# A change to a kernel

A Trainium2 kernel in raw Bass. Each change is traced through the code before it is run; then its result is given, and at the end why.

## The inputs

From the reference program:

~~~python
kernel_name = 'mk_gnn_preln_d2_gnn_r8_1206c7'
~~~

The reference program's inputs, by name, type and shape:

~~~text
x: float32 [12500, 256]
src: int32 [200000]
dst: int32 [200000]
edge_attr_16: float32 [200000, 16]
edge_attr_4: float32 [200000, 4]
L0_gnn_W_up0: float32 [64, 64]
L0_gnn_W_up1: float32 [64, 64]
L0_gnn_M1: float32 [16, 64]
L0_gnn_M2: float32 [64, 64]
L0_gnn_M3: float32 [64, 64]
L0_gnn_M4: float32 [64, 256]
L0_gnn_W_lin0: float32 [64, 64]
L0_gnn_W_lin1: float32 [64, 64]
L0_gnn_Wsc0: float32 [64, 64]
L0_gnn_Wsc1: float32 [64, 64]
L0_gnn_Wc0: float32 [64, 5]
L0_gnn_Wc1: float32 [64, 4]
L0_gnn_WB0: float32 [64, 64]
L0_gnn_WB1: float32 [64, 64]
L0_gnn_gamma0: float32 [64]
L0_gnn_beta0: float32 [64]
L0_gnn_gamma1: float32 [64]
L1_gnn_W1: float32 [256, 256]
L1_gnn_al1: float32 [4, 64]
L1_gnn_ar1: float32 [4, 64]
L1_gnn_b1: float32 [256]
L1_gnn_W2: float32 [256, 256]
L1_gnn_al2: float32 [4, 64]
L1_gnn_ar2: float32 [4, 64]
L1_gnn_b2: float32 [256]
~~~

## The kernel

This version passes the check below. Parts that the changes do not touch are left out, as marked.

~~~python
from contextlib import ExitStack
import numpy as np
import concourse.bass as bass
from concourse import mybir
F32, I32, BF16 = mybir.dt.float32, mybir.dt.int32, mybir.dt.bfloat16
ALU, ACT = mybir.AluOpType, mybir.ActivationFunctionType
X = mybir.AxisListType.X
P = 128
N, E, C, H, HID, R = 12500, 200000, 64, 4, 64, 16
D = 4 * C
NT = -(-N // P)
NP_ = NT * P
# ... lines 13 to 16 left out
SBT = 32
SB = -(-E // (SBT * P))
T = SB * SBT
EP = T * P
TG = 14
TP = T // TG
CH = EP // P
GR = D + 2 * H
FR = D + H
SPARE = 4
# ... lines 27 to 30 left out
class Signal:
    def __init__(self, sem, per=1, inc=1, ahead=0):
        self.sem, self.per, self.inc, self.base = sem, per, inc, ahead * per * inc
    def at(self, i, k=None, back=0):
        k = (self.per if k is None else k) - back * self.per
        return i * (self.per * self.inc) + (self.base + k * self.inc)
class Count:
    def __init__(self, sem):
        self.sem, self.n = sem, 0
    def up(self, ins):
        ins.then_inc(self.sem, 1)
        self.n += 1
        return self.n
def bc(ap, dim, shape):
    return ap.unsqueeze(dim).to_broadcast(shape)
def col(ap, n):
    return bass.IndirectOffsetOnAxis(ap=ap[:, n:n + 1], axis=0)
# ... lines 48 to 53 left out
def program(nc, a, out):
    q = Shared()
    q.a, q.out, q.sems = a, out, []
    top = ExitStack()
    with top:
# ... lines 59 to 62 left out
        def sb(ctx, name, shape, dt=F32):
            return ctx.enter_context(nc.sbuf_tensor(unique(name), shape, dt))
        def pb(ctx, name, shape, dt=F32):
            return ctx.enter_context(nc.psum_tensor(unique(name), shape, dt))
        def sem(name):
            q.sems.append(nc.alloc_semaphore(name=unique(name)))
            return q.sems[-1]
        def dram(name, shape, dt=F32):
            return nc.dram_tensor(name, shape, dt, kind="Internal").ap()
        q.sb, q.pb, q.sem = sb, pb, sem
        q.table0 = dram("table0", (NP_, D))
        q.table1 = dram("table1", (NP_, FR))
        q.hT_d = dram("hT_d", (P, 2, NP_))
        q.oT_d = dram("oT_d", (NQUAD, P, 4, 2 * P))
        q.x1_d = dram("x1_d", (NP_, D))
        q.er_d = dram("er_d", (NP_, H))
        q.sums0_x = dram("sums0", (4 * P + EP, D))
        q.sums0 = q.sums0_x[4 * P:, :]
        q.spare = 4 * P * D
        q.sums1 = dram("sums1", (EP, GR))
# ... lines 83 to 89 stand in the diff
        q.lastpos = sb(top, "lastpos", [P, T])
        q.whole = sb(top, "whole", [P, T])
        q.start_f = sb(top, "start_f", [P, SB, P], BF16)
        q.start_b = sb(top, "start_b", [P, SB, P], BF16)
        q.samep = sb(top, "samep", [P, CH])
        q.chunk_node = sb(top, "chunk_node", [P, 1], I32)
        q.head_idx = sb(top, "head_idx", [TP, TG], I32)
        q.fix_idx = sb(top, "fix_idx", [TP, TG], I32)
        q.node_id = sb(top, "node_id", [P, P], I32)
        q.cut_idx = sb(top, "cut_idx", [P, P], I32)
        q.cut_f = sb(top, "cut_f", [P, P])
        q.upto = sb(top, "upto", [P, P])
        q.row_idx = sb(top, "row_idx", [P, P], I32)
        q.first_idx = sb(top, "first_idx", [P, P], I32)
# ... lines 104 to 110 stand in the diff
        layer0_edges(nc, q)
        cleared(nc, q)
        stitch(nc, q, q.sums0, D, "s0")
        layer0_update(nc, q)
        layer0_norm_and_gat_nodes(nc, q)
        cleared(nc, q)
        for n in (1, 2):
# ... lines 118 to 122 left out
def structure(nc, q):
    a, sb, pb = q.a, q.sb, q.pb
    line = a["dst_line"]
    with ExitStack() as c:
        ii = sb(c, "ii", [P, P], I32)
        d, dp, dn = (sb(c, n, [TP, TG, P], I32) for n in ("d", "dp", "dn"))
        same, pos, lp = (sb(c, n, [TP, TG, P]) for n in ("same", "pos", "lp"))
        wh, link, fi = (sb(c, n, [TP, TG]) for n in ("wh", "link", "fi"))
        fi_i = sb(c, "fi_i", [TP, TG], I32)
        hi_i, lo_i = (sb(c, n, [TP, TG], I32) for n in ("hi_i", "lo_i"))
        hi, lo = (sb(c, n, [TP, TG]) for n in ("hi", "lo"))
        oh = sb(c, "oh", [TP, 2, TG, P], BF16)
        cnt, cum, zero = (sb(c, n, [P, P]) for n in ("cnt", "cum", "zero"))
        m = [sb(c, f"m{k}", [P, SB, P], I32) for k in range(2)]
# ... lines 137 to 150 stand in the diff
        own = Count(q.sem("st_pool"))
        made = {}
        lay = [(src, dst, g0) for src, dst in ((lp, q.lastpos), (same, q.whole)) for g0 in range(0, TG, 4)]
        flat = lambda x: x[:, :, :].rearrange("p g e -> p (g e)")[:, ::-1]
        with nc.Block() as block:
            @block.gpsimd
            def _(eng):
                eng.iota(ii[:, :], pattern=[[1, P]], base=0, channel_multiplier=0).then_inc(s_io, 1)
                n = own.up(eng.memset(q.ident[:, :], 0.0))
                eng.wait_ge(own.sem, n)
                eng.affine_select(out=q.ident[:, :], in_=q.ident[:, :], compare_op=ALU.not_equal, fill=1.0, base=0,
                                  pattern=[[-1, P]], channel_multiplier=1).then_inc(s_id, 1)
                n = own.up(eng.memset(q.upper[:, :], 1.0))
                eng.wait_ge(own.sem, n)
                eng.affine_select(out=q.upper[:, :], in_=q.upper[:, :], compare_op=ALU.is_gt, fill=0.0, base=0,
                                  pattern=[[1, P]], channel_multiplier=-1).then_inc(s_up, 1)
                eng.iota(fi_i[:, :], pattern=[[TP * P, TG]], base=0, channel_multiplier=P).then_inc(s_fi, 1)
                eng.iota(q.node_id[:, :], pattern=[[P, P]], base=0, channel_multiplier=1).then_inc(s_nid, 1)
                eng.wait_ge(s_nid, 1)
            @block.vector
            def _(eng):
# ... lines 172 to 177 left out
                eng.wait_ge(s_d, 48)
# ... lines 179 to 193 left out
                    made["oh"] = dv.up(eng.tensor_tensor(oh[:, j, :, :], bc(v[:, :], 2, [TP, TG, P]),
                                                         bc(q.iota_f[:TP, :], 1, [TP, TG, P]), ALU.is_equal))
# ... lines 196 to 198 left out
                made["lp"] = n = dv.up(eng.tensor_tensor_scan(flat(lp), flat(same), flat(pos), 0.0, ALU.mult, ALU.add))
# ... lines 200 to 211 left out
                eng.tensor_copy(q.head_idx[:, :], fi[:, :])
                f = dv.up(eng.tensor_tensor(fi[:, :], fi[:, :], link[:, :], ALU.add))
                eng.wait_ge(dv.sem, k)
                made["cut"] = dv.up(eng.tensor_scalar(cum[:, :], cum[:, :], float(T - 1), None, ALU.min))
                eng.wait_ge(dv.sem, f)
                eng.tensor_copy(q.fix_idx[:, :], fi[:, :])
                made["whole"] = dv.up(eng.tensor_copy(same[:, :, :], bc(wh[:, :], 2, [TP, TG, P])))
# ... lines 219 to 240 stand in the diff
                    eng.wait_ge(s_lp, x + 1)
                    made["lay"].append(dv.up(eng.tensor_copy(
                        dst[:, g0 * TP:g1 * TP].rearrange("p (g t) -> p g t", t=TP), ps[x % 2][:, 0:g1 - g0, 0:TP])))
                eng.wait_ge(s_c, 32)
                eng.tensor_tensor(q.samep[:, :], c0[:, :], c1[:, :], ALU.is_equal)
                eng.tensor_copy(q.chunk_node[:, :], c0[:, 0:1])
                for x, mask in enumerate((q.start_f, q.start_b)):
                    if x == 0:
                        eng.wait_ge(s_m0, 64)
                    eng.wait_ge(s_m1, 64 * (x + 1))
# ... lines 251 to 257 left out
            def _(eng):
                view = lambda o: line[o:o + EP].rearrange("(g p e) -> p g e", p=TP, e=P)
                for x, o in ((dp, 0), (d, 1), (dn, 2)):
                    eng.dma_start(x[:, :, :], view(o)).then_inc(s_d, 16)
                for x, o in ((c0, 1), (c1, 0)):
                    eng.dma_start(x[:, :], line[o:o + EP].rearrange("(p e) -> p e", p=P)).then_inc(s_c, 16)
                mview = lambda o: line[o:o + EP].rearrange("(s t e) -> t s e", t=SBT, e=P)
                for h in range(H):
                    eng.dma_start(m[0][h * SBT:(h + 1) * SBT, :, :], mview(1)).then_inc(s_m0, 16)
                for h in range(H):
                    eng.dma_start(m[1][h * SBT:(h + 1) * SBT, :, :], mview(0)).then_inc(s_m1, 16)
                eng.wait_ge(dv.sem, made["z"])
                eng.dma_start(q.er_start.rearrange("(p e) h -> p (e h)", p=P), z[:, :]).then_inc(s_z, 16)
# ... lines 271 to 283 stand in the diff
                eng.wait_ge(dv.sem, made["oh"])
                for g in range(TG):
                    ins = eng.matmul(hist[:, :], oh[:, 0, g, :], oh[:, 1, g, :], start=g == 0, stop=g == TG - 1)
                ins.then_inc(s_hist, 1)
                eng.wait_ge(s_up, 1)
                eng.wait_ge(dv.sem, made["cum"])
                eng.matmul(pre[:, :], q.upper[:, :], cum[:, P - 1:P], start=True, stop=True).then_inc(s_pre, 1)
                eng.wait_ge(s_id, 1)
                eng.wait_ge(dv.sem, made["cut"])
                eng.transpose(hist[:, :], cum[:, :], q.ident[:, :]).then_inc(s_cumT, 1)
                for x, (src, dst, g0) in enumerate(lay):
                    eng.wait_ge(dv.sem, max(made["lp"] if src is lp else made["whole"], made["lay"][x - 2] if x > 1 else 0))
# ... lines 296 to 298 left out
def layer0_nodes(nc, q):
    a, sb, pb = q.a, q.sb, q.pb
    B = 3
    with ExitStack() as c:
# ... lines 303 to 305 left out
        st, mv, rs = (sb(c, n, [P, 2, 2, w]) for n, w in (("st", 6), ("mv", 2), ("rs", 1)))
# ... lines 307 to 309 left out
        up = [sb(c, f"up{b}", [P, 2, D]) for b in range(B)]
        pT = [pb(c, f"pT{b}", [P, 2, 2 * P]) for b in range(2)]
        pU = [pb(c, f"pU{b}", [P, 2, D]) for b in range(2)]
        s_wz, s_w = q.sem("n0_wz"), q.sem("n0_w")
        s_x, s_tab, s_hts = ([q.sem(f"n0_{n}{b}") for b in range(B)] for n in ("x", "tab", "hts"))
        s_end = [q.sem(f"n0_end{b}") for b in range(2)]
        s_mv, s_rs, s_z, s_le, s_pT, s_h, s_pU, s_up = (q.sem("n0_" + n) for n in ("mv", "rs", "z", "le", "pT", "h", "pU", "up"))
        dv = Count(q.sem("n0_dv"))
        xin = a["x"].rearrange("(i k p) d -> i p k d", k=2, p=P)
        table = q.table0.rearrange("(i k p) d -> i p k d", k=2, p=P)
        with nc.Block() as block:
            @block.sync
            def _(eng):
                for i in range(B):
                    eng.dma_start(x[i][:, :, :], xin[i, :, :, :]).then_inc(s_x[i], 16)
                eng.wait_ge(s_wz, 1)
                for j in range(2):
                    for h in range(2):
                        eng.dma_start(wup[h * C:(h + 1) * C, j, h * C:(h + 1) * C],
                                      a[f"L0_gnn_W_up{min(2 * j + h, 1)}"]).then_inc(s_w, 16)
                for i in range(NPAIR + 1):
                    if i < NPAIR:
                        eng.wait_ge(s_h, i + 1)
                        eng.dma_start(q.hT_d[:, :, i * 2 * P:(i + 1) * 2 * P], hT[i % B][:, :, :]).then_inc(s_hts[i % B], 16)
                        if i + B < NPAIR:
                            eng.wait_ge(s_z, i + 1)
# ... lines 336 to 352 left out
            def _(eng):
                eng.memset(wup[:, :, :], 0.0).then_inc(s_wz, 1)
                def stats(i):
                    eng.wait_ge(s_x[i % B], 16 * (i // B + 1))
                    if i > 1:
                        eng.wait_ge(s_z, i - 1)
# ... lines 359 to 365 left out
                for i in range(NPAIR):
# ... lines 367 to 377 left out
                    ins.then_inc(s_z, 1)
# ... lines 379 to 384 left out
            def _(eng):
                eng.wait_ge(s_w, 64)
                for i in range(NPAIR + 1):
                    if i < NPAIR:
                        eng.wait_ge(s_z, i + 1)
# ... lines 390 to 406 left out
            def _(eng):
                def root(i):
                    eng.wait_ge(s_mv, i + 1)
                    eng.activation(rs[:, i % 2, :, :], mv[:, i % 2, :, 1:2], ACT.Sqrt, bias=q.eps_c[:, 0:1]).then_inc(s_rs, 1)
                root(0)
                for i in range(NPAIR + 1):
                    if i + 1 < NPAIR:
                        if i > 0:
                            eng.wait_ge(s_z, i)
                        root(i + 1)
                    if i < NPAIR:
# ... lines 418 to 421 left out
                        eng.activation(hT[i % B][:, :, :], pT[i % 2][:, :, :], ACT.Relu).then_inc(s_h, 1)
                    if i > 0:
# ... lines 424 to 427 left out
                        eng.activation(up[p % B][:, :, :], pU[p % 2][:, :, :], ACT.Copy).then_inc(s_up, 1)
def node_edges(nc, q):
    sb, pb = q.sb, q.pb
    with ExitStack() as c:
# ... lines 432 to 434 left out
        s_cut, s_cutT, s_cum, s_out, s_in, s_made, s_T = (q.sem("ne_" + n) for n in ("cut", "cutT", "cum", "out", "in", "made", "T"))
        dv = Count(q.sem("ne_dv"))
# ... lines 437 to 466 left out
                eng.dma_start(line(1), cum[:, :]).then_inc(s_out, 16)
                eng.dma_start(q.behind_d[0:1], non[0, 0:1]).then_inc(s_out, 16)
                eng.wait_ge(s_out, 32)
                eng.dma_start(beg[:, :], line(0)).then_inc(s_in, 16)
def layer0_edges(nc, q):
    a, sb, pb = q.a, q.sb, q.pb
    B = 4
# ... lines 474 to 520 stand in the diff
            body(SB - 1, True)
        with nc.Block() as block:
            @block.sync
            def _(eng):
                for s in s_st:
# ... lines 526 to 576 stand in the diff
            def _(eng):
                def body(i, last):
                    for g in range(B):
                        eng.wait_ge(s_ix[g].sem, s_ix[g].at(i))
                        eng.wait_ge(s_msg.sem, s_msg.at(i, 2 * g + 2, back=1))
                        eng.nop(nofuse=True)
                        for j in range(8):
                            eng.indirect_dma_start(out=gb[:, g, j, :, :].rearrange("p a c -> p (a c)"), out_offset=None,
                                                   in_=q.table0[:, :],
                                                   in_offset=bass.IndirectOffsetOnAxis(ap=ix[:, g, j:j + 1], axis=0)).then_inc(s_g[g].sem, 16)
                over(eng, body)
            @block.tensor
            def _(eng):
                eng.sem_inc(s_sum.sem, s_sum.base - 1)
                def first_layer(m):
                    for g in range(2):
# ... lines 593 to 600 stand in the diff
                        for h in range(2):
# ... lines 602 to 618 stand in the diff
                first_layer(0)
                for n in range(2):
# ... lines 621 to 711 stand in the diff
                        nonlocal n
                        n += 1
# ... lines 714 to 725 stand in the diff
                        eng.wait_ge(dv.sem, dv.at(i, n))
                        k1 = own(eng.tensor_tensor(dots[:, :, :, :], x1, s1, ALU.mult))
                        eng.wait_ge(s_ts.sem, s_ts.at(i, k))
# ... lines 729 to 745 stand in the diff
    sb, pb = q.sb, q.pb
    gat = cw > D
    base, skip = (sums, 0) if gat else (q.sums0_x, q.spare)
    CK = T // 4
    with ExitStack() as c:
        tl, hd, cp = (sb(c, n, [TP, TG, cw]) for n in ("tl", "hd", "cp"))
        tT = sb(c, "tT", [P, 2, T])
        cb = sb(c, "cb", [P, 2, 1 + T])
        ps = [pb(c, f"ps{k}", [P, 4, P]) for k in range(2)]
        if gat:
            dT, mT, al, gm = (sb(c, n, [H, T]) for n in ("dT", "mT", "al", "gm"))
# ... lines 757 to 762 left out
        s_fac, s_exp, s_al, s_ff, s_dm, s_sum = (q.sem(f"{name}_{n}") for n in ("fac", "exp", "al", "ff", "dm", "sum"))
        s_out, s_fin = (q.sem(f"{name}_{n}") for n in ("out", "fin"))
        dv = Count(q.sem(f"{name}_dv"))
        made = {"used": [], "dme": [], "fu": [], "ou": []}
# ... lines 767 to 771 left out
        with nc.Block() as block:
            @block.sync
            def _(eng):
                eng.dma_start(tl[:, :, :], sums.rearrange("(g p e) c -> p g e c", p=TP, e=P)[:, :, P - 1, :]).then_inc(s_tl, 16)
            @block.vector
            def _(eng):
                made["cb"] = dv.up(eng.memset(cb[:, :, 0:1], 0.0))
                if gat:
# ... lines 780 to 783 left out
                    for x, gs in enumerate([g for g in fours for _ in range(2)]):
                        eng.wait_ge(s_dm, x + 1)
                        dst = (mT, dT)[x % 2]
# ... lines 787 to 792 left out
                    eng.tensor_tensor(al[:, :], mT[:, :], cm[:, 1:], ALU.subtract).then_inc(s_fac, 1)
# ... lines 794 to 823 left out
                if gat:
                    eng.wait_ge(s_sum, 1)
                    n = dv.up(eng.tensor_copy(cp[:, :, D:GR], pf[:TP, 0, 0:TG * 2 * H].rearrange("p (g c) -> p g c", c=2 * H)))
                eng.wait_ge(s_hd, 16 * TG)
                eng.wait_ge(dv.sem, n)
                if gat:
                    n = dv.up(eng.tensor_tensor(mx[:, :, :], hd[:, :, D + H:GR], cp[:, :, D + H:GR], ALU.max))
                    eng.wait_ge(dv.sem, n)
                    for x in (hd, cp):
                        eng.tensor_tensor(x[:, :, D + H:GR], x[:, :, D + H:GR], mx[:, :, :], ALU.subtract).then_inc(s_al, 1)
# ... lines 834 to 840 left out
            def _(eng):
                eng.wait_ge(s_tl, 16)
                if gat:
                    for x, gs in enumerate([g for g in fours for _ in range(2)]):
                        if x > 1:
                            eng.wait_ge(dv.sem, made["dme"][x - 2])
# ... lines 847 to 850 left out
                for x, gs in enumerate(pairs):
                    if x > 1:
                        eng.wait_ge(dv.sem, made["used"][x - 2])
# ... lines 854 to 857 left out
                if gat:
                    eng.wait_ge(dv.sem, made["dme"][-1])
                    eng.wait_ge(s_exp, 2)
                    eng.wait_ge(dv.sem, made["gm"])
                    for x, (j, ts) in enumerate(chunks):
                        if x > 2:
                            eng.wait_ge(dv.sem, made["fu"][x - 3])
# ... lines 865 to 867 left out
                    eng.wait_ge(dv.sem, made["fu"][-1])
                    eng.wait_ge(dv.sem, made["cd"])
# ... lines 870 to 873 left out
                    ins.then_inc(s_sum, 1)
                eng.wait_ge(dv.sem, made["cb"])
                for x, gs in enumerate(pairs):
                    y = len(pairs) + x
                    if x > 1:
                        eng.wait_ge(dv.sem, made["ou"][x - 2])
                    else:
                        eng.wait_ge(dv.sem, made["used"][len(pairs) - 2 + x])
# ... lines 882 to 895 left out
            def _(eng):
# ... lines 897 to 900 left out
                for g in range(TG):
                    eng.indirect_dma_start(out=base, element_offset=skip, out_offset=col(q.fix_idx, g), in_=hd[:, g, :],
                                           in_offset=None, bounds_check=EP - 1, oob_is_err=False).then_inc(s_fix, 16)
                eng.wait_ge(s_fix, 16 * TG)
def tiles_of(g):
    return range(4 * g, min(4 * g + 4, NT))
def layer0_update(nc, q):
    a, sb, pb = q.a, q.sb, q.pb
    RB = 3
    with ExitStack() as c:
# ... lines 911 to 915 left out
        rows = [sb(c, f"rows{b}", [P, 4, D]) for b in range(RB)]
# ... lines 917 to 922 left out
        sq = sb(c, "sq", [P, 3, 2 * P])
# ... lines 924 to 927 left out
        s_wz, s_w, s_sw, s_stat = (q.sem("up_" + n) for n in ("wz", "w", "sw", "stat"))
        s_row, s_hs = ([q.sem(f"up_{n}{b}") for b in range(RB)] for n in ("row", "hs"))
        s_st = [q.sem(f"up_st{b}") for b in range(2)]
        s_m, s_pG, s_gT, s_pA, s_sq, s_B, s_pO, s_o, s_bn, s_rt = (q.sem("up_" + n) for n in ("m", "pG", "gT", "pA", "sq", "B", "pO", "o", "bn", "rt"))
        dv = Count(q.sem("up_dv"))
# ... lines 933 to 936 left out
        with nc.Block() as block:
            @block.sync
            def _(eng):
                eng.wait_ge(s_wz, 1)
                for h in range(2):
                    for n in range(2):
                        eng.dma_start(wl[half(h), n, :], a[f"L0_gnn_W_lin{n}"]).then_inc(s_w, 16)
                        eng.dma_start(wbd[half(h), n, half(h)], a[f"L0_gnn_WB{n}"]).then_inc(s_w, 16)
                        eng.dma_start(wsd[half(h), n, half(h)], a[f"L0_gnn_Wsc{n}"]).then_inc(s_w, 16)
                    eng.dma_start(wc[half(h), 0:5], a["L0_gnn_Wc0"]).then_inc(s_w, 16)
# ... lines 947 to 1082 left out
            def _(eng):
# ... lines 1084 to 1089 left out
                def squares(g):
                    w, b = width(g), g % 2
                    eng.wait_ge(s_pA, g + 1)
                    eng.activation(a0[b][:, 0:w], pA[b][0][:, 0, 0:w], ACT.Copy)
                    for h in range(2):
                        ins = eng.activation(s4[b][:, h, :, 0:w], pA[b][h][:, :, 0:w], ACT.Square)
                    ins.then_inc(s_sq, 1)
# ... lines 1097 to 1120 left out
def layer0_norm_and_gat_nodes(nc, q):
    a, sb, pb = q.a, q.sb, q.pb
    B = 3
    with ExitStack() as c:
# ... lines 1125 to 1129 left out
        st, mv, rs = (sb(c, n, [P, 2, 4, w]) for n, w in (("st", 6), ("mv", 2), ("rs", 1)))
# ... lines 1131 to 1135 left out
        s_w, s_we = q.sem("n1_w"), q.sem("n1_we")
        s_in, s_x1 = ([q.sem(f"n1_{n}{b}") for b in range(B)] for n in ("in", "x1"))
        s_tab, s_sc = ([q.sem(f"n1_{n}{b}") for b in range(2)] for n in ("tab", "sc"))
        s_n, s_pN, s_mv, s_rs, s_z, s_pZ, s_h, s_pF, s_f = (q.sem("n1_" + n) for n in ("n", "pN", "mv", "rs", "z", "pZ", "h", "pF", "f"))
        dv = Count(q.sem("n1_dv"))
# ... lines 1141 to 1144 left out
        with nc.Block() as block:
# ... lines 1146 to 1216 left out
            def _(eng):
# ... lines 1218 to 1233 left out
                def features(g):
                    eng.wait_ge(s_h, g + 1)
                    if g > 0:
                        eng.wait_ge(s_f, g)
                    for i in range(size(g)):
                        for j in range(2):
                            ins = eng.matmul(pF[:, i, 0:GR], hT[g % 2][:, j, i * P:(i + 1) * P], we[:, j, :], start=j == 0, stop=j == 1)
                    ins.then_inc(s_pF, 1)
# ... lines 1242 to 1281 left out
def gat_output(nc, q, n):
    a, sb, pb = q.a, q.sb, q.pb
    B = 3
    with ExitStack() as c:
        bias = sb(c, "bias", [P, D])
        ns = sb(c, "ns", [P, P])
        rd = sb(c, "rd", [P, 4, H])
        rows = [sb(c, f"rows{b}", [P, 4, GR]) for b in range(B)]
# ... lines 1290 to 1293 left out
        dv = Count(q.sem(f"o{n}_dv"))
# ... lines 1295 to 1298 left out
        if n == 1:
# ... lines 1300 to 1305 left out
            s_w, s_we, s_pZ, s_h, s_pF, s_f = (q.sem(f"o{n}_" + y) for y in ("w", "we", "pZ", "h", "pF", "f"))
            s_tab, s_sc = ([q.sem(f"o{n}_{y}{b}") for b in range(2)] for y in ("tab", "sc"))
        else:
            x1 = [sb(c, f"x1{b}", [P, 4, D]) for b in range(B)]
            s_x1, s_out = ([q.sem(f"o{n}_{y}{b}") for b in range(B)] for y in ("x1", "out"))
        with nc.Block() as block:
# ... lines 1312 to 1432 left out
            if n == 1:
                @block.tensor
                def _(eng):
# ... lines 1436 to 1443 left out
                    def features(g):
                        eng.wait_ge(s_h, g + 1)
                        if g > 0:
                            eng.wait_ge(s_f, g)
                        for i in range(size(g)):
                            for j in range(2):
                                ins = eng.matmul(pF[:, i, 0:GR], hT[g % 2][:, j, i * P:(i + 1) * P], we[:, j, :], start=j == 0, stop=j == 1)
                        ins.then_inc(s_pF, 1)
# ... lines 1452 to 1458 left out
    sb = q.sb
# ... lines 1460 to 1480 left out
def gat_edges(nc, q, n):
    a, sb, pb = q.a, q.sb, q.pb
    NQ = SBT // 4
    with ExitStack() as c:
# ... lines 1485 to 1490 left out
        sel = sb(c, f"sel_g{n}", [P, 2, 4, P])
        ost = sb(c, f"ost_g{n}", [P, 2, 4, GR])
        pE = pb(c, f"pE{n}", [P, P])
        pW = pb(c, f"pW{n}", [P, 2, P])
        po = [pb(c, f"po{k}_{n}", [P, 2, 512]) for k in range(2)]
# ... lines 1496 to 1498 left out
        s_g = [Signal(q.sem(nm(f"g{p}")), per=SBT, inc=16) for p in range(2)]
        s_elc = Signal(q.sem(nm("elc")))
        s_elT = Signal(q.sem(nm("elT")))
        s_d = Signal(q.sem(nm("d")))
        s_w = Signal(q.sem(nm("w")))
        s_wT = Signal(q.sem(nm("wT")))
        s_we = Signal(q.sem(nm("we")))
        s_msg = Signal(q.sem(nm("msg")), per=NQ)
        s_sum = Signal(q.sem(nm("sum")), per=2 * NQ, ahead=2)
        s_ev = Signal(q.sem(nm("ev")), per=2 * NQ, ahead=1)
        s_st = [Signal(q.sem(nm(f"st{p}")), per=NQ // 2, inc=16, ahead=1) for p in range(2)]
        dv = Signal(q.sem(nm("dv")), per=6)
        out_v = q.sums1.rearrange("(b j p) c -> b p j c", j=4, p=P)
        def over(eng, body, first=None):
# ... lines 1513 to 1642 left out
def kernel(**inputs):
# ... lines 1644 to 1649 left out
    src, dst = _np.asarray(inputs["src"]), _np.asarray(inputs["dst"])
# ... lines 1651 to 1674 left out
~~~

## The check

Each version is built for the chip and then run in the instruction-level simulator with its race detector on. The run must end, and the outputs must be finite and agree with the reference within bounds. A version can fail by a data race, a semaphore race, a deadlock, NaN or inf, wrong values, a read of memory that it has not written, or a refusal by the build. The simulator fills memory that was never written with NaN and refuses most reads of bytes that still belong to an earlier tile.

## Change 1, to the kernel above

~~~diff
--- before.py
+++ after.py
@@ -83,7 +83,6 @@
         q.er_start = dram("er_start", (EP, H))
         q.behind_d = dram("behind", (1 + P * P,))
         q.er_edge = dram("er_edge", (H, EP))
-        q.pos_d = dram("pos_d", (5, EP + SPARE * 8 * P), BF16)
         q.iota_f = sb(top, "iota_f", [P, P])
         q.ident = sb(top, "ident", [P, P])
         q.upper = sb(top, "upper", [P, P])
@@ -104,7 +103,6 @@
         q.some = sb(top, "some", [P, P])
         q.eps_c = sb(top, "eps_c", [P, 1])
         q.stat = sb(top, "stat", [P, 4])
-        q.steps = sb(top, "steps", [5, P], BF16)
         structure(nc, q)
         layer0_nodes(nc, q)
         node_edges(nc, q)
@@ -137,14 +135,9 @@
         eq = sb(c, "eq", [P, SB, P], BF16)
         c0, c1 = (sb(c, n, [P, CH], I32) for n in ("c0", "c1"))
         z = sb(c, "z", [P, CH * H])
-        mp, one = (sb(c, n, [TP, TG, P], BF16) for n in ("mp", "one"))
-        prow = (oh[:, 0, :, :], oh[:, 1, :, :], mp[:, :, :], one[:, :, :], one[:, :, :])
-        n2, nl = (sb(c, n, [1, P], I32) for n in ("n2", "nl"))
-        nrow = sb(c, "nrow", [1, 5, P], BF16)
         ps = [pb(c, f"ps_s{k}", [P, 4, P]) for k in range(2)]
-        sq_i, sl_i = dn, dp
         hist, pre = pb(c, "hist", [P, P]), pb(c, "pre", [P, 1])
-        s_d, s_m0, s_m1, s_c, s_z, s_pos = (q.sem("st_" + n) for n in ("d", "m0", "m1", "c", "z", "pos"))
+        s_d, s_m0, s_m1, s_c, s_z = (q.sem("st_" + n) for n in ("d", "m0", "m1", "c", "z"))
         s_io, s_id, s_up, s_fi, s_nid = (q.sem("st_" + n) for n in ("io", "id", "up", "fi", "nid"))
         s_hist, s_pre, s_cumT, s_lp = (q.sem("st_" + n) for n in ("hist", "pre", "cumT", "lp"))
         dv = Count(q.sem("st_dv"))
@@ -219,22 +212,6 @@
                 eng.wait_ge(s_cumT, 1)
                 eng.tensor_copy(q.cut_f[:, :], hist[:, :])
                 eng.tensor_copy(q.cut_idx[:, :], hist[:, :])
-                k = dv.up(eng.tensor_tensor(sq_i[:, :, :], lp[:, :, :], lp[:, :, :], ALU.mult))
-                f = dv.up(eng.tensor_tensor(n2[:, :], q.iota_f[0:1, :], q.iota_f[0:1, :], ALU.mult))
-                eng.memset(prow[3], 1.0)
-                eng.memset(nrow[:, 0:2, :], 1.0)
-                eng.tensor_scalar(prow[2], lp[:, :, :], -2.0, None, ALU.mult)
-                eng.tensor_copy(nrow[:, 2, :], q.iota_f[0:1, :])
-                eng.wait_ge(dv.sem, k)
-                k = dv.up(eng.tensor_scalar(sl_i[:, :, :], sq_i[:, :, :], 127, None, ALU.bitwise_and))
-                eng.wait_ge(dv.sem, f)
-                f = dv.up(eng.tensor_scalar(nl[:, :], n2[:, :], 127, None, ALU.bitwise_and))
-                eng.wait_ge(dv.sem, k)
-                eng.tensor_copy(prow[1], sl_i[:, :, :])
-                made["prow"] = dv.up(eng.tensor_tensor(prow[0], sq_i[:, :, :], sl_i[:, :, :], ALU.subtract))
-                eng.wait_ge(dv.sem, f)
-                eng.tensor_copy(nrow[:, 4, :], nl[:, :])
-                made["nrow"] = dv.up(eng.tensor_tensor(nrow[:, 3, :], n2[:, :], nl[:, :], ALU.subtract))
                 made["lay"] = []
                 for x, (src, dst, g0) in enumerate(lay):
                     g1 = min(g0 + 4, TG)
@@ -271,13 +248,6 @@
                 eng.wait_ge(dv.sem, made["m1"])
                 for h in range(H):
                     eng.dma_start(m[1][h * SBT:(h + 1) * SBT, :, :], mview(2)).then_inc(s_m1, 16)
-                eng.wait_ge(dv.sem, made["prow"])
-                for r in range(5):
-                    eng.dma_start(q.pos_d[r, 0:EP].rearrange("(g p e) -> p g e", p=TP, e=P), prow[r]).then_inc(s_pos, 16)
-                    eng.dma_start(q.pos_d[r, EP:].rearrange("(p e) -> p e", e=P), one[0:SPARE * 8, 0, :]).then_inc(s_pos, 16)
-                eng.wait_ge(dv.sem, made["nrow"])
-                eng.dma_start(q.steps[:, :], nrow[0:1, :, :]).then_inc(s_pos, 16)
-                eng.wait_ge(s_pos, 176)
                 eng.wait_ge(s_z, 16)
             @block.tensor
             def _(eng):
@@ -474,47 +444,47 @@
     K = 2 * B
     with ExitStack() as c:
         m1 = sb(c, "m1", [4 * R, 2 * HID])
-        m23 = sb(c, "m23", [2 * HID, 2, HID])
+        m23 = sb(c, "m23", [2 * HID, 2, 2 * HID])
         m4 = sb(c, "m4", [2 * HID, D])
         at = sb(c, "at", [4 * R, 2, HALF])
         sh = sb(c, "sh", [P, B, 8, 4])
         ix = sb(c, "ix", [P, B, 8], I32)
-        pos = sb(c, "pos", [5, 2, SBT // 2, P], BF16)
         gb = sb(c, "gb", [P, B, 8, 4, C])
         r = [sb(c, f"r{n}", [P, 2, HALF]) for n in range(2)]
         r3 = sb(c, "r3", [P, 2, 2, HALF])
+        behind2 = sb(c, "behind2", [P, T])
+        sq = sb(c, "sq", [P, 4, P])
         sel = sb(c, "sel", [P, 4, 4, P])
-        msg = sb(c, "msg", [P, 2, 4, 4, C])
-        tmp = sb(c, "tmp", [P, 2, 4, 4, C])
+        msg = sb(c, "msg", [P, 4, 4, 4, C])
+        tmp = sb(c, "tmp", [P, 4, 4, C])
         dots = sb(c, "dots", [P, 4, 3, C])
         qd = sb(c, "qd", [P, 4, C])
-        ost = sb(c, "ost", [P, 2, 4, D])
+        ost = sb(c, "ost", [P, 4, 4, D])
         pm = pb(c, "pm", [P, 2, HALF])
         pt = [pb(c, f"pt{k}", [P, 4, D]) for k in range(2)]
         po = pb(c, "po", [P, 4, D])
-        s_wz, s_w, s_m4 = (q.sem("l0_" + n) for n in ("wz", "w", "m4"))
-        s_at = [Signal(q.sem(f"at{m}"), inc=16, ahead=1 - m) for m in range(2)]
-        s_pos = [Signal(q.sem(f"pos{m}"), inc=16) for m in range(2)]
+        s_wz, s_w, s_m4, s_bh = (q.sem("l0_" + n) for n in ("wz", "w", "m4", "bh"))
+        s_at = [Signal(q.sem(f"at{m}"), inc=16, ahead=1) for m in range(2)]
         s_sh = [Signal(q.sem(f"sh{g}"), inc=16) for g in range(B)]
         s_ix = [Signal(q.sem(f"ix{g}"), inc=16) for g in range(B)]
         s_g = [Signal(q.sem(f"g{g}"), per=8, inc=16) for g in range(B)]
         s_mm = Signal(q.sem("mm"), per=6)
         s_si = Signal(q.sem("si"), per=6)
-        s_mm.base = s_si.base = 3
+        s_mm.base = s_si.base = 4
         s_pt = Signal(q.sem("pt"), per=K)
         s_ts = Signal(q.sem("ts"), per=K)
-        s_dd = Signal(q.sem("dd"), per=K)
+        s_sq = Signal(q.sem("sq"), per=K)
         s_sel = Signal(q.sem("sel"), per=K, ahead=1)
         s_msg = Signal(q.sem("msg"), per=K, ahead=1)
         s_sum = Signal(q.sem("sum"), per=K, ahead=1)
         s_ev = Signal(q.sem("ev"), per=K, ahead=1)
-        s_st = [Signal(q.sem(f"st{k}"), per=B, inc=16, ahead=1) for k in range(2)]
+        s_st = [Signal(q.sem(f"st{k}"), per=2, inc=16, ahead=1) for k in range(4)]
         dv = Signal(q.sem("dv"), per=K * 8, ahead=1)
         out_v = q.sums0_x.rearrange("(b j p) c -> b p j c", j=4, p=P)
-        pos_v = q.pos_d.rearrange("r (s t e) -> r s t e", t=SBT // 2, e=P)
         hid = lambda h: slice(h * HID, (h + 1) * HID)
         group = lambda k: ((k - 1) // 2) % B
         pair = lambda k: ((k - 1) // 4) % 2
+        radial = {1: 1, 2: 2, 4: 3, 5: 4, 6: 5, 8: 6}
         def over(eng, body):
             with eng.Fori(0, SB - 1) as i:
                 body(i, False)
@@ -526,51 +496,49 @@
                     eng.sem_inc(s.sem, s.base)
                 def features(i, m):
                     eng.dma_start(at[:, m, :], a["rbf"][i * 2 + m, :, :]).then_inc(s_at[m].sem, 16)
-                def positions(i, m):
-                    eng.dma_start(pos[:, m, :, :], pos_v[:, i * 2 + m, :, :]).then_inc(s_pos[m].sem, 16)
-                def edges(i, g):
+                def rows(i, g):
                     eng.dma_start(ix[:, g, :], a["src_cols"][i * B + g, :, :]).then_inc(s_ix[g].sem, 16)
+                def harmonics(i, g):
                     eng.dma_start(sh[:, g, :, :].rearrange("p t k -> p (t k)"), a["sh"][i * B + g, :, :]).then_inc(s_sh[g].sem, 16)
                 def body(i, last):
                     for k in range(1, K + 1):
                         eng.wait_ge(s_ev.sem, s_ev.at(i, k - 1))
                         eng.nop(nofuse=True)
-                        eng.dma_start(out_v[i * K + (k - 1), :, :, :], ost[:, (k - 1) % 2, :, :]).then_inc(s_st[(k - 1) % 2].sem, 16)
-                        if k == 4:
-                            eng.wait_ge(s_mm.sem, s_mm.at(i, 1))
+                        eng.dma_start(out_v[i * K + (k - 1), :, :, :], ost[:, (k - 1) % 4, :, :]).then_inc(s_st[(k - 1) % 4].sem, 16)
+                        if k in (4, 8) and not last:
+                            eng.wait_ge(s_mm.sem, s_mm.at(i, radial[k]))
                             eng.nop(nofuse=True)
-                            features(i + 1, 1)
-                        if k == 8 and not last:
-                            eng.wait_ge(s_mm.sem, s_mm.at(i, 4))
+                            features(i + 2, k // 4 - 1)
+                        if k % 2 == 1 and not last:
+                            eng.wait_ge(s_g[group(k)].sem, s_g[group(k)].at(i))
                             eng.nop(nofuse=True)
-                            features(i + 2, 0)
+                            rows(i + 1, group(k))
                         if k % 2 == 0 and not last:
                             eng.wait_ge(s_msg.sem, s_msg.at(i, k))
                             eng.nop(nofuse=True)
-                            edges(i + 1, group(k))
-                            if k in (4, 8):
-                                eng.wait_ge(s_sel.sem, s_sel.at(i, k))
-                                eng.nop(nofuse=True)
-                                positions(i + 1, pair(k))
+                            harmonics(i + 1, group(k))
                 for g in range(B):
-                    edges(0, g)
+                    rows(0, g)
                 for m in range(2):
                     features(0, m)
-                    positions(0, m)
+                for g in range(B):
+                    harmonics(0, g)
                 eng.wait_ge(s_wz, 1)
                 for h in range(2):
                     for g in range(2):
                         eng.dma_start(m1[(2 * g + h) * R:(2 * g + h + 1) * R, hid(h)], a["L0_gnn_M1"]).then_inc(s_w, 16)
                     eng.dma_start(m4[hid(h), :], a["L0_gnn_M4"]).then_inc(s_w, 16)
                     for n in range(2):
-                        eng.dma_start(m23[hid(h), n, :], a[f"L0_gnn_M{n + 2}"]).then_inc(s_w, 16)
-                eng.wait_ge(s_mm.sem, 1)
-                features(1, 0)
+                        eng.dma_start(m23[hid(h), n, hid(h)], a[f"L0_gnn_M{n + 2}"]).then_inc(s_w, 16)
+                for m, done in ((0, 1), (1, 4)):
+                    eng.wait_ge(s_mm.sem, done)
+                    features(1, m)
                 over(eng, body)
                 eng.wait_ge(s_ev.sem, s_ev.at(SB - 1, K))
-                eng.dma_start(out_v[SB * K, :, :, :], ost[:, K % 2, :, :]).then_inc(s_st[K % 2].sem, 16)
+                eng.dma_start(out_v[SB * K, :, :, :], ost[:, K % 4, :, :]).then_inc(s_st[K % 4].sem, 16)
                 eng.wait_ge(s_st[0].sem, s_st[0].at(SB - 1) + 16)
-                eng.wait_ge(s_st[1].sem, s_st[1].at(SB - 1))
+                for s in s_st[1:]:
+                    eng.wait_ge(s.sem, s.at(SB - 1))
                 for m in range(2):
                     eng.wait_ge(s_at[m].sem, 16 * (SB + 1))
             @block.gpsimd
@@ -593,8 +561,8 @@
                         ins = eng.matmul(pm[:, g, :], m1[2 * R * g:2 * R * (g + 1), :], at[2 * R * g:2 * R * (g + 1), m, :], start=True, stop=True)
                     ins.then_inc(s_mm.sem, 1)
                 def next_layer(n):
-                    for x, y in ((0, 0), (1, 1), (0, 1), (1, 0)):
-                        ins = eng.matmul(pm[hid(y), x, :], m23[hid(x), n, :], r[n][hid(x), y, :], start=True, stop=True)
+                    for g in range(2):
+                        ins = eng.matmul(pm[:, g, :], m23[:, n, :], r[n][:, g, :], start=True, stop=True)
                     ins.then_inc(s_mm.sem, 1)
                 def paths(k):
                     for j in range(2):
@@ -602,17 +570,12 @@
                             j0 = (2 * ((k - 1) % 2) + j) * P
                             ins = eng.matmul(pt[k % 2][:, 2 * h + j, :], r3[hid(h), pair(k), group(k) % 2, j0:j0 + P], m4[hid(h), :], start=True, stop=True)
                     ins.then_inc(s_pt.sem, 1)
-                def distances(k):
-                    for j in range(4):
-                        ins = eng.matmul(pm[:, 0, j * P:(j + 1) * P], pos[:, pair(k), 4 * ((k - 1) % 4) + j, :], q.steps[:, :], start=True, stop=True)
-                    ins.then_inc(s_dd.sem, 1)
                 def sums(i, k):
                     eng.wait_ge(s_msg.sem, s_msg.at(i, k))
                     eng.wait_ge(s_sel.sem, s_sel.at(i, k))
                     eng.wait_ge(s_ev.sem, s_ev.at(i, k - 1))
                     for j in range(4):
-                        eng.matmul(po[:, j, :], sel[:, k % 4, j, :], msg[:, k % 2, j, :, :].rearrange("p a c -> p (a c)"), start=True, stop=False)
-                        ins = eng.matmul(po[:, j, 2 * C:D], sel[:, k % 4, j, :], tmp[:, k % 2, j, 2:4, :].rearrange("p a c -> p (a c)"), start=False, stop=True)
+                        ins = eng.matmul(po[:, j, :], sel[:, k % 4, j, :], msg[:, k % 4, j, :, :].rearrange("p a c -> p (a c)"), start=True, stop=True)
                     ins.then_inc(s_sum.sem, 1)
                 eng.wait_ge(s_m4, 1)
                 eng.wait_ge(s_at[0].sem, 16)
@@ -621,91 +584,90 @@
                     eng.wait_ge(s_si.sem, n + 1)
                     next_layer(n)
                 eng.wait_ge(s_si.sem, 3)
-                eng.wait_ge(s_pos[0].sem, 16)
                 paths(1)
-                distances(1)
+                eng.wait_ge(s_at[1].sem, 16)
+                first_layer(1)
                 def body(i, last):
                     for k in range(1, K + 1):
-                        x = k if k < 5 else k - 1
                         if not (last and k == K):
                             eng.wait_ge(s_msg.sem, s_msg.at(i, k - 1))
-                            if k == 4:
-                                eng.wait_ge(s_pos[1].sem, s_pos[1].at(i))
-                                eng.wait_ge(s_si.sem, s_si.at(i, 3))
-                            if k == 8:
-                                eng.wait_ge(s_pos[0].sem, s_pos[0].at(i + 1))
-                                eng.wait_ge(s_si.sem, s_si.at(i, 6))
+                            if k in (4, 8):
+                                eng.wait_ge(s_si.sem, s_si.at(i, radial[k] - 1))
+                            eng.nop(nofuse=True)
                             paths(k + 1)
-                            eng.wait_ge(s_sel.sem, s_sel.at(i, k))
-                            if k not in (1, 5) and not (last and k > 5):
-                                eng.wait_ge(s_si.sem, s_si.at(i, x - 1))
-                            distances(k + 1)
                         sums(i, k - 1)
-                        if k in (1, 5):
-                            if not (last and k == 5):
-                                m = 1 - pair(k)
+                        if k in radial and not (last and k > 2):
+                            eng.wait_ge(s_si.sem, s_si.at(i, radial[k] - 1))
+                            if k in (4, 8):
+                                m = k // 4 - 1
                                 eng.wait_ge(s_at[m].sem, s_at[m].at(i, 1))
-                                eng.wait_ge(s_sel.sem, s_sel.at(i, k + 1))
+                                eng.nop(nofuse=True)
                                 first_layer(m)
-                        elif k not in (4, 8) and not (last and k > 4):
-                            eng.wait_ge(s_si.sem, s_si.at(i, x - 1))
-                            eng.wait_ge(s_sel.sem, s_sel.at(i, k + 1))
-                            eng.nop(nofuse=True)
-                            next_layer((k - 2) % 4)
+                            else:
+                                eng.nop(nofuse=True)
+                                next_layer((k - 1) % 4)
                 over(eng, body)
                 sums(SB - 1, K)
             @block.scalar
             def _(eng):
                 eng.sem_inc(s_ev.sem, s_ev.base - 1)
                 eng.sem_inc(s_sel.sem, s_sel.base)
-                def silu(n, m):
-                    dst = (r[0][:, :, :], r[1][:, :, :], r3[:, m, :, :])[n]
+                def silu(dst):
                     eng.activation(dst, pm[:, :, :], ACT.Silu).then_inc(s_si.sem, 1)
+                def squares(i, k):
+                    eng.wait_ge(s_sel.sem, s_sel.at(i, k - 1))
+                    for j in range(4):
+                        ins = eng.activation(sq[:, j, :], q.iota_f[:, :], ACT.Square, scale=2.0,
+                                             bias=behind2[:, bass.ds(i * (4 * K) + (4 * (k - 1) + j), 1)])
+                    ins.then_inc(s_sq.sem, 1)
+                def choose(i, k):
+                    eng.wait_ge(s_sq.sem, s_sq.at(i, k))
+                    eng.wait_ge(s_sum.sem, s_sum.at(i, k - 4))
+                    eng.activation(sel[:, k % 4, :, :], sq[:, :, :], ACT.Relu, scale=-1.0, bias=1.0).then_inc(s_sel.sem, 1)
                 def scaled(i, k):
                     eng.wait_ge(s_pt.sem, s_pt.at(i, k))
                     for j in range(4):
                         w = pt[k % 2][:, j, :].rearrange("p (a c) -> p a c", c=C)[:, 0:3:2, :]
                         ins = eng.activation(w, w, ACT.Copy, scale=sh[:, group(k), 4 * ((k - 1) % 2) + j, 0:1])
                     ins.then_inc(s_ts.sem, 1)
-                def choose(i, k):
-                    eng.wait_ge(s_dd.sem, s_dd.at(i, k))
-                    eng.wait_ge(s_sum.sem, s_sum.at(i, k - 4))
-                    eng.activation(sel[:, k % 4, :, :], pm[:, 0, :].rearrange("p (j e) -> p j e", e=P), ACT.Relu, scale=-1.0, bias=1.0).then_inc(s_sel.sem, 1)
                 def evac(i, k):
                     eng.wait_ge(s_sum.sem, s_sum.at(i, k))
-                    eng.wait_ge(s_st[k % 2].sem, s_st[k % 2].at(i, (k + 2) // 2 - 1))
+                    eng.wait_ge(s_st[k % 4].sem, s_st[k % 4].at(i, (k - 1) // 4))
                     for j in (0, 2):
-                        ins = eng.activation(ost[:, k % 2, j:j + 2, :], po[:, j:j + 2, :], ACT.Copy)
+                        ins = eng.activation(ost[:, k % 4, j:j + 2, :], po[:, j:j + 2, :], ACT.Copy)
                     ins.then_inc(s_ev.sem, 1)
-                for n in range(3):
+                for n, dst in enumerate((r[0][:, :, :], r[1][:, :, :], r3[:, 0, :, :], r[0][:, :, :])):
                     eng.wait_ge(s_mm.sem, n + 1)
-                    silu(n, 0)
+                    silu(dst)
+                eng.wait_ge(s_bh, 1)
+                squares(0, 1)
                 eng.wait_ge(s_sh[0].sem, 16)
                 scaled(0, 1)
                 choose(0, 1)
                 def body(i, last):
                     for k in range(1, K + 1):
-                        x = k if k < 5 else k - 1
                         if not (last and k == K):
+                            squares(i, k + 1)
                             if k % 2 == 0:
                                 eng.wait_ge(s_sh[group(k + 1)].sem, s_sh[group(k + 1)].at(i + k // K))
                             scaled(i, k + 1)
                             choose(i, k + 1)
                         evac(i, k - 1)
-                        if k not in (4, 8) and not (last and k > 4):
-                            eng.wait_ge(s_mm.sem, s_mm.at(i, x))
-                            silu((k - 1) % 4, 1 - pair(k))
+                        if k in radial and not (last and k > 2):
+                            eng.wait_ge(s_mm.sem, s_mm.at(i, radial[k]))
+                            silu({0: r[0][:, :, :], 1: r[1][:, :, :], 2: r3[:, 1 - pair(k), :, :]}[k % 4])
                 over(eng, body)
                 evac(SB - 1, K)
             @block.vector
             def _(eng):
-                eng.memset(m1[:, :], 0.0).then_inc(s_wz, 1)
+                eng.memset(m1[:, :], 0.0)
+                eng.memset(m23[:, :, :], 0.0).then_inc(s_wz, 1)
                 eng.sem_inc(dv.sem, dv.base)
+                eng.tensor_scalar(behind2[:, :], q.lastpos[:, :], -2.0, None, ALU.mult).then_inc(s_bh, 1)
+                eng.memset(sel[:, 0, :, :], 0.0)
+                eng.memset(msg[:, :, :, :, :], 0.0).then_inc(s_msg.sem, s_msg.base)
                 eng.wait_ge(s_w, 160)
                 eng.tensor_scalar(m4[:, 3 * C:D], m4[:, 3 * C:D], float(np.float32(1.0) / np.sqrt(np.float32(3.0))), None, ALU.mult).then_inc(s_m4, 1)
-                eng.memset(sel[:, 0, :, :], 0.0)
-                eng.memset(tmp[:, :, :, :, :], 0.0)
-                eng.memset(msg[:, :, :, :, :], 0.0).then_inc(s_msg.sem, s_msg.base)
                 def body(i, last):
                     n = 0
                     def own(ins):
@@ -714,12 +676,12 @@
                         ins.then_inc(dv.sem, 1)
                         return n
                     for k in range(1, K + 1):
-                        g, b = group(k), k % 2
+                        g, b = group(k), k % 4
                         ts = slice(4 * ((k - 1) % 2), 4 * ((k - 1) % 2) + 4)
                         x0 = gb[:, g, ts, 0, :]
                         x1 = gb[:, g, ts, 1:4, :]
                         s1 = bc(sh[:, g, ts, 1:4], 3, [P, 4, 3, C])
-                        w = pt[b][:, :, :].rearrange("p t (a c) -> p t a c", c=C)
+                        w = pt[k % 2][:, :, :].rearrange("p t (a c) -> p t a c", c=C)
                         if k % 2 == 1:
                             eng.wait_ge(s_g[g].sem, s_g[g].at(i))
                             eng.wait_ge(s_sh[g].sem, s_sh[g].at(i))
@@ -729,17 +691,18 @@
                         k2 = own(eng.tensor_tensor(w[:, :, 1, :], x0, w[:, :, 1, :], ALU.mult))
                         eng.wait_ge(dv.sem, dv.at(i, k1))
                         k3 = own(eng.tensor_tensor(qd[:, :, :], dots[:, :, 0, :], dots[:, :, 1, :], ALU.add))
-                        eng.wait_ge(s_sum.sem, s_sum.at(i, k - 2))
+                        eng.wait_ge(s_msg.sem, s_msg.at(i, k - 1))
+                        k4 = own(eng.tensor_tensor(tmp[:, :, 1:4, :], x1, bc(w[:, :, 2, :], 2, [P, 4, 3, C]), ALU.mult))
+                        eng.wait_ge(s_sum.sem, s_sum.at(i, k - 4))
                         eng.wait_ge(dv.sem, dv.at(i, k2))
-                        k4 = own(eng.tensor_tensor(msg[:, b, :, 1:4, :], bc(w[:, :, 1, :], 2, [P, 4, 3, C]), s1, ALU.mult))
+                        k5 = own(eng.tensor_tensor(msg[:, b, :, 1:4, :], bc(w[:, :, 1, :], 2, [P, 4, 3, C]), s1, ALU.mult))
                         eng.wait_ge(dv.sem, dv.at(i, k3))
-                        k5 = own(eng.tensor_tensor(qd[:, :, :], qd[:, :, :], dots[:, :, 2, :], ALU.add))
-                        k6 = own(eng.tensor_tensor(tmp[:, b, :, 1:4, :], x1, bc(w[:, :, 2, :], 2, [P, 4, 3, C]), ALU.mult))
-                        k7 = own(eng.tensor_tensor(tmp[:, b, :, 0, :], x0, w[:, :, 0, :], ALU.mult))
-                        eng.wait_ge(dv.sem, dv.at(i, k5))
+                        k6 = own(eng.tensor_tensor(qd[:, :, :], qd[:, :, :], dots[:, :, 2, :], ALU.add))
+                        k7 = own(eng.tensor_tensor(tmp[:, :, 0, :], x0, w[:, :, 0, :], ALU.mult))
+                        eng.wait_ge(dv.sem, dv.at(i, k6))
                         k8 = own(eng.tensor_tensor(msg[:, b, :, 0, :], qd[:, :, :], w[:, :, 3, :], ALU.mult))
                         eng.wait_ge(dv.sem, dv.at(i, k8))
-                        eng.tensor_tensor(msg[:, b, :, 0:2, :], msg[:, b, :, 0:2, :], tmp[:, b, :, 0:2, :], ALU.add).then_inc(s_msg.sem, 1)
+                        eng.tensor_tensor(msg[:, b, :, :, :], msg[:, b, :, :, :], tmp[:, :, :, :], ALU.add).then_inc(s_msg.sem, 1)
                     assert n == dv.per
                 over(eng, body)
 def stitch(nc, q, sums, cw, name):
~~~

### Trace

1. Hunks in order.
 - `program`: drops DRAM `pos_d` and SBUF `steps`.
 - `structure`: drops `mp`, `one`, `prow`, `nrow`, `n2`, `nl`, the `sq_i`/`sl_i` aliases, `s_pos`, the vector ops and the stores.
 - `layer0_edges` allocations: `m23` doubles in width, `pos` goes, `behind2` [P, T] and `sq` arrive, `msg` and `ost` get 4 slots, `tmp` gets one.
 - Signals: `s_at` ahead=1, `s_mm`/`s_si` base 4, `s_dd` becomes `s_sq`, `s_bh` is new, `s_st` is 4 semaphores with `per=2`; the `radial` map is new.
 - Sync, tensor, scalar and vector bodies are rewritten around these.

2. Do names survive the removals? `made["prow"]`, `made["nrow"]`, `s_pos` and `pos_v` lose their producers together with all printed users. `wait_ge(s_pos, 176)` goes with its 11 DMAs. `lay` and `made["lay"]` stay. `q.lastpos` is still filled from `lp`, so `behind2` has a source, written in an earlier block.

3. Selection arithmetic. `squares` gives (2e − 2·lastpos)², and `choose` gives relu(1 − that): 1 on equality, at most 0 otherwise. Partition is the edge, free index is e, the same orientation as the old matmul of `pos` against `steps`. The column is i·32 + 4(k−1) + j. `squares(i, 9)` reads the next superblock's first columns and is skipped for the last one, so it stays inside T.

4. Is `sq` safe as a single buffer? `squares(i,k)` waits `s_sel.at(i, k - 1)`, so the earlier `choose` has read it. `choose` waits `s_sq.at(i, k)`, so the squares have landed. For (0,1) the wait is 8, met by `eng.sem_inc(s_sel.sem, s_sel.base)`. `behind2` is guarded by `wait_ge(s_bh, 1)`.

5. Radial counts. The prologue gives mm 1..4 (first 0, next 0, next 1, first 1) and si 1..4. At i=0, k=1, the tensor engine waits si 4, runs `next_layer(0)` to reach mm 5, and ACT writes `r[1]`. At k=2 mm 6 leads to `r3[:,1]`. `paths(5)` at k=4 waits si.at(0,2)=6, which is that write. k=4,5,6 make `r3[:,0]` for the next superblock; `paths(9)` at k=8 waits si.at(0,5). The last trip keeps only k=1,2. `pm` is rewritten only after the silu that reads it, through `radial[k] - 1`.

6. Feature loads: `s_at` waits 16i+32 for `features(i+1,m)`. Two prologue loads per m plus SB−1 loop loads total SB+1, which equals the final wait 16·(SB+1). The largest index, 2·SB+1, was also loaded by the old code. Each reload waits for mm 3 or mm 6 of its trip, so `at` is free.

7. Block-diagonal `m23`: the memset carries `s_wz`, ten weight DMAs give 160, and the vector engine's `s_w` wait leads to `s_m4`, on which the tensor engine waits. The Trainium skill states the VectorE queue is strict FIFO, so `m1`'s earlier memset is covered. `next_layer` with K=128 writes one bank per g.

8. Messages. `sel[:,0]` and `msg` are zeroed before `s_msg` reaches 8, so the dummy `sums(0,0)` reads zeros. `tmp` is written fully by k4 and k7 before the final add, and `s_msg.at(i, k - 1)` protects its reuse. Slot `msg[k%4]` is reused after `s_sum.at(i, k - 4)`. Eight `own` calls times 8 equals `dv.per`=64. `paths(k+1)` waits for message k−1, the last reader of the same `pt`.

9. Gather buffers: `rows(i+1,g)` now waits `s_g[g].at(i)`, all eight gathers of g, so `ix` has been read. `harmonics` waits `s_msg.at(i,k)` for even k, after the vector engine's last use of `sh`; ACT's use precedes that through `s_ts`.

10. Output ring. Can ACT overwrite an `ost` slot before its store has read it? Writer: `evac(i,k)` into `ost[:, k % 4]`, after `wait_ge(s_st[k % 4].sem, s_st[k % 4].at(i, (k - 1) // 4))`. Reader: sync stores `ost[:, (k - 1) % 4]` for k=1..8, meaning evac indices 0..7. Base is 1·2·16=32, pre-added, and `at(i,x)` = 32i + 32 + 16x.

11. Slots 1 to 3 by hand. evac(0,1): x=0, wait 32, no earlier store. evac(0,5): x=1, wait 48, one store of slot 1 complete. evac(1,1): wait 64, two stores. Slots 2 and 3 follow the same count: indices 2, 6 and 3, 7 give x=0, 1.

12. Slot 0 by hand. evac(0,0): x=(−1)//4=−1, wait 16, harmless. Its store adds 16, taking the semaphore to 48 on completion. evac(0,4): x=3//4=0, wait 32, already met by the base alone. It needs 48. evac(1,0): wait 48, but the store of index 4 completes only at 64. Final evac(SB−1,8): x=1, wait 32(SB−1)+48, one short of both stores of that trip. Slot 0 is one store behind throughout. The removed formula `(k + 2) // 2 - 1` gave 0 for k=0 and 1 for k=2, exact for two slots.

13. Does anything else order store 0 before evac(0,4)? ACT's other waits there are on `s_sum`, `s_pt`, `s_sq`, `s_mm` and `s_sh`. The chain behind sum 4 needs `ix`, `sh` and gathers of superblock 0 for groups 0 and 1, `sh` of group 2 and feature loads into `at`, all issued before the loop or on gpsimd, and weights issued before it. Sync waits `s_ev` to issue store 0 but never waits for its completion in the body. Nothing in that chain depends on the store's completion. The Trainium skill also says completion is not FIFO per issuing engine and that the full increment is the ordering available. So the DMA read of `ost[:,0]` and ACT's write of it are unordered.

14. Remaining places. PSUM: `pm` 2, `pt` 4, `po` 2 banks if HALF is 512 (its line is left out). `po` halves share a bank, but each group is now one matmul with start=True, so clearing bits loses nothing. SBUF growth is about 15 KiB net, and no total near the limit appears. No wait cycle shows: ACT's `choose(k+1)` needs sum k−3, and the tensor engine's `sums(k-1)` needs sel and msg k−1.

15. Weighing: arithmetic, counts of the radial pipeline and new buffers hold. The single fault is slot 0 of `ost`, whose wait admits the rewrite before the store is known complete. Timing may keep the values right, yet a race detector should report the unordered pair on every schedule, first at evac(0,4). Forecast: a data race.

Verdict before the run: it fails with a data race (chance of passing: 5 in 100).

### Result

The version failed with a data race.

~~~text
RaceCondition: Single-core race (core 0)
WRITE(ost_1) without proper synchronization with prior op READ(ost_1) that updates st0_1 to 48, but this WRITE only waited on st0_1 >= 32. The prior op is SDMA packets on HWDGE queue of SP (qSPDynamicHW) engines 0,1,2,3,4,5,6,7,8,9,10,11,12,13,14,15 (#194 on engine 0).
Prior Instruction I-2904 :  SP DMACopy out=[dt.float32@sums0_set:R[SP_tmp_2902][[256, 128], [32768, 4], [1, 256]], R64[SP_bcreg1_lo:SP_bcreg1_hi]] in=[dt.float32@ost_1_set:[[4096, 128], [256, 4], [1, 256]], R64[SP_bcreg1_lo:SP_bcreg1_hi]] queue=qSPDynamicHW mode=Copy oob_is_err=True cce_op=AluOpType.bypass single_packet=False ant_dge_precooked=True  update:S[st0_1]+=16
Current Instruction I-3950 : ACT Activation wait:S[st0_1]>=R[Activation_tmp_3807] out=[dt.float32@ost_1_set:[[4096, 128], [1, 512]]] in=[dt.float32@po_1_set:[[1024, 128], [1, 512]], 0, 1, 0] func=ActivationFunctionType.Copy 
~~~

## Trying a fix

Step 12 found this. The message's `ost_1` is `ost`; I-2904 is store 0, raising `st0_1` from base 32 to 48; I-3950 fits `evac(0,4)`, whose `(k - 1) // 4` gives 32. Slot 0 needs `k // 4`, also correct for slots 1 to 3.

~~~diff
--- before.py
+++ after.py
@@ -633,5 +633,5 @@
                 def evac(i, k):
                     eng.wait_ge(s_sum.sem, s_sum.at(i, k))
-                    eng.wait_ge(s_st[k % 4].sem, s_st[k % 4].at(i, (k - 1) // 4))
+                    eng.wait_ge(s_st[k % 4].sem, s_st[k % 4].at(i, k // 4))
                     for j in (0, 2):
                         ins = eng.activation(ost[:, k % 4, j:j + 2, :], po[:, j:j + 2, :], ACT.Copy)
~~~

`evac(0,0)` now waits 32, the base that sync adds; `evac(0,4)` waits 48, `evac(1,0)` 64 and the final one 32·SB+32, each exactly the earlier slot-0 stores. Slots 1 to 3 keep their counts. Every awaited store is issued four evacuations earlier, so no cycle arises, and no space is added. The end waits already match. A second fault hidden in the rewritten pipeline remains possible, but its recounted waits look sound. Chance of passing: 91 in 100.

The patched version passed the check.

The pass confirms that the changed count on slot 0 was all this check still objected to; the patched version was not run on a chip. The patch cures the fault: ACT now waits for every earlier store of the slot and for none beyond them. The four-slot `ost` ring and the rest of the change stay, and the final `evac(SB - 1, K)` is mended by the same line.

## Why change 1 failed

The rule is that ACT may rewrite a ring slot only once every store that has read it is known complete, here by the full completion count on the slot's semaphore; with four slots that is `k // 4` stores in the trip. The code supplies these counts. Before the change, `(k + 2) // 2 - 1` equals `k // 2`, the exact count for two slots.

On a chip the harm is possible, not run: by the DMA page of the Trainium skill only the full increment shows that a DMA is done, so ACT could overwrite rows not yet read and `sums0_x` would get later rows.

The trace in hindsight. Steps 12 and 13 decided it, and both conclusions hold: slot 0 is one store behind, and no other wait orders the pair. Step 12's remaining values recount as stated: 16 for k=0, 48 at `evac(1,0)` against 64, and 32(SB−1)+48 at the end. Step 11's 32, 48 and 64 for slot 1 hold as well.

Two details are false, and neither bears on the verdict. Step 13's list of ACT's other waits leaves out `s_sel` in `squares`, a semaphore that ACT raises itself. Step 14's "about 15 KiB net" is too high: with T = 1568 the allocations of `layer0_edges` add 25,216 bytes per partition and drop 12,288, and `steps` drops another 256, which leaves about 12.4 KiB.

Step 14 rested on the left-out line for `HALF` and on an SBUF total that is not printed; the patched version's pass settles that the build accepts both. It also settles under this check the doubts closed in steps 4 to 9, since those lines are the same there.

To carry over. When a change alters the number of slots in a store ring, recompute the wait's index for every residue of k, above all k = 0 and multiples of the slot count, and compare it with the number of stores that must have completed on that slot's semaphore.
